# Tail of the second feed-forward pass: per-tile output stores, final sum of the last tile on VectorE, and a later mask transpose

A Trainium2 kernel in raw Bass, reviewed for correctness before it was run.

## The reference

~~~python
import numpy as np
import jax
import jax.numpy as jnp
def _softmax(x, axis=-1):
    return jax.nn.softmax(x, axis=axis)
def _gelu(x):
    return jax.nn.gelu(x, approximate=True)
def _silu(x):
    return jax.nn.silu(x)
def _sigmoid(x):
    return jax.nn.sigmoid(x)
def _layernorm(x, axis=-1, eps=1e-05):
    m = jnp.mean(x, axis=axis, keepdims=True)
    v = jnp.var(x, axis=axis, keepdims=True)
    return (x - m) / jnp.sqrt(v + eps)
def _scatter_add(tgt, idx, src, axis=0):
    return tgt.at[idx].add(src)
def _segment_sum(src, seg, n):
    return jax.ops.segment_sum(src, seg, n)
kernel_name = 'mk_macaron_d1_jaxref_r4_a49bb4'
def setup_inputs(seed: int=0):
    np.random.seed(seed)
    _w = jnp.asarray
    def _L0_attn_setup():
        import jax, jax.numpy as jnp
        import numpy as np
        B, T, D, H = (4, 512, 256, 16)
        HD = D // H
        EPS = 1e-05
        NEG = 10000000000.0
        key = jax.random.key(seed)
        k1, k2, k3 = jax.random.split(key, 3)
        return {'target': jax.random.normal(k1, (B, T, D), dtype=jnp.float32), 'w_qkv': jax.random.normal(k2, (D, 3 * D), dtype=jnp.float32) * 0.02, 'w_proj': jax.random.normal(k3, (D, D), dtype=jnp.float32) * (0.02 / np.sqrt(24.0)), 'b_proj': jnp.zeros((D,), dtype=jnp.float32), 'ln_gamma': jnp.ones((D,), dtype=jnp.float32), 'ln_beta': jnp.zeros((D,), dtype=jnp.float32)}
    _L0_attn_in = _L0_attn_setup()
    def _L0_ffn_setup():
        import jax, jax.numpy as jnp
        import numpy as np
        B, T, D_IN, D_OUT = (4, 512, 256, 256)
        N_EXPERTS, N_ACTIVE = (8, 2)
        key = jax.random.key(seed)
        k1, k2, k3, k4, k5 = jax.random.split(key, 5)
        s_in = 1.0 / np.sqrt(D_IN)
        x = jax.random.normal(k1, (B, T, D_IN), dtype=jnp.float32)
        w_router = jax.random.uniform(k2, (N_EXPERTS, D_IN), jnp.float32, -s_in, s_in)
        b_router = jax.random.uniform(k3, (N_EXPERTS,), jnp.float32, -s_in, s_in)
        w_experts = jax.random.uniform(k4, (N_EXPERTS, D_OUT, D_IN), jnp.float32, -s_in, s_in)
        b_experts = jax.random.uniform(k5, (N_EXPERTS, D_OUT), jnp.float32, -s_in, s_in)
        return {'x': x, 'w_router': w_router, 'b_router': b_router, 'w_experts': w_experts, 'b_experts': b_experts}
    _L0_ffn_in = _L0_ffn_setup()
    _d = {'L0_attn_target': _L0_attn_in['target'], 'L0_attn_w_qkv': _L0_attn_in['w_qkv'], 'L0_attn_w_proj': _L0_attn_in['w_proj'], 'L0_attn_b_proj': _L0_attn_in['b_proj'], 'L0_attn_ln_gamma': _L0_attn_in['ln_gamma'], 'L0_attn_ln_beta': _L0_attn_in['ln_beta'], 'L0_ffn_w_router': _L0_ffn_in['w_router'], 'L0_ffn_b_router': _L0_ffn_in['b_router'], 'L0_ffn_w_experts': _L0_ffn_in['w_experts'], 'L0_ffn_b_experts': _L0_ffn_in['b_experts']}
    _x0 = _d['L0_attn_target']
    _d['L0_attn_target'] = jax.random.normal(jax.random.fold_in(jax.random.key(seed), 1), (4, 1024, 256), dtype=_x0.dtype)
    del _x0
    return _d
def reference(L0_attn_target, L0_attn_w_qkv, L0_attn_w_proj, L0_attn_b_proj, L0_attn_ln_gamma, L0_attn_ln_beta, L0_ffn_w_router, L0_ffn_b_router, L0_ffn_w_experts, L0_ffn_b_experts):
    def _L0_attn_ref(target, w_qkv, w_proj, b_proj, ln_gamma, ln_beta):
        import jax, jax.numpy as jnp
        import numpy as np
        B, T, D, H = (4, 512, 256, 16)
        HD = D // H
        EPS = 1e-05
        NEG = 10000000000.0
        b, t, d = target.shape
        resid = target
        qkv = target @ w_qkv
        q, k, v = jnp.split(qkv, 3, axis=-1)
        q = q.reshape(b, t, H, HD).transpose(0, 2, 1, 3)
        k = k.reshape(b, t, H, HD).transpose(0, 2, 1, 3)
        v = v.reshape(b, t, H, HD).transpose(0, 2, 1, 3)
        scores = jnp.einsum('bhqd,bhkd->bhqk', q, k) * (1.0 / np.sqrt(HD))
        causal = (jnp.arange(t)[:, None] >= jnp.arange(t)[None, :]).astype(scores.dtype)
        scores = scores * causal - (1.0 - causal) * NEG
        attn = jax.nn.softmax(scores, axis=-1)
        out = jnp.einsum('bhqk,bhkd->bhqd', attn, v)
        out = out.transpose(0, 2, 1, 3).reshape(b, t, d)
        proj = out @ w_proj + b_proj
        x = proj + resid
        mu = jnp.mean(x, axis=-1, keepdims=True)
        var = jnp.var(x, axis=-1, keepdims=True)
        return (x - mu) * jax.lax.rsqrt(var + EPS) * ln_gamma + ln_beta
    def _L0_ffn_ref(x, w_router, b_router, w_experts, b_experts):
        import jax, jax.numpy as jnp
        import numpy as np
        B, T, D_IN, D_OUT = (4, 512, 256, 256)
        N_EXPERTS, N_ACTIVE = (8, 2)
        gamma = jax.nn.softmax(jnp.einsum('btd,ed->bte', x, w_router) + b_router, axis=-1)
        _, expert_ids = jax.lax.top_k(gamma, N_ACTIVE)
        mask = (expert_ids[..., None] == jnp.arange(N_EXPERTS)).any(axis=-2)
        y_all = jnp.einsum('btd,eod->bteo', x, w_experts) + b_experts
        y = jnp.einsum('bte,bteo->bto', mask.astype(x.dtype), y_all)
        return y
    x = L0_attn_target
    x = x + 0.5 * _L0_ffn_ref(_layernorm(x, axis=-1), L0_ffn_w_router, L0_ffn_b_router, L0_ffn_w_experts, L0_ffn_b_experts)
    x = x + _L0_attn_ref(_layernorm(x, axis=-1), L0_attn_w_qkv, L0_attn_w_proj, L0_attn_b_proj, L0_attn_ln_gamma, L0_attn_ln_beta)
    x = x + 0.5 * _L0_ffn_ref(_layernorm(x, axis=-1), L0_ffn_w_router, L0_ffn_b_router, L0_ffn_w_experts, L0_ffn_b_experts)
    return x
_drawn_inputs = setup_inputs
def setup_inputs(seed=0):
    import zlib
    import numpy as np
    out = dict(_drawn_inputs(seed))
    spreads = {'L0_attn_b_proj': (0.0, 0.1),
     'L0_attn_ln_gamma': (1.0, 0.2),
     'L0_attn_ln_beta': (0.0, 0.1)}
    factors = {'L0_attn_w_qkv': 8.0, 'L0_attn_w_proj': 8.0}
    for name, (base, spread) in spreads.items():
        noise = np.random.default_rng([zlib.crc32(name.encode()), seed]).standard_normal(out[name].shape)
        drawn = base * np.exp(spread * noise) if base else spread * noise
        out[name] = jnp.asarray(drawn.astype(out[name].dtype))
    for name, factor in factors.items():
        out[name] = (out[name] * factor).astype(out[name].dtype)
    return out
~~~

## The kernel before

This version passed the check below.

Parts that the change does not touch are left out, as marked.

~~~python
from contextlib import ExitStack
import concourse.bass as bass
import numpy as np
from concourse import mybir
F32 = mybir.dt.float32
F32R = mybir.dt.float32r
BF16 = mybir.dt.bfloat16
ALU = mybir.AluOpType
ACT = mybir.ActivationFunctionType
AX = mybir.AxisListType
ds = bass.ds
P = 128
BATCH, SEQ, D = 4, 1024, 256
TOK = BATCH * SEQ
NT = TOK // P
DK = D // P
NE = 8
HEADS, HD = 16, 16
CH = 512
TPC = CH // P
NCH = TOK // CH
EPS = 1e-5
GH = 4
HGS = HEADS // GH
NG = BATCH * HGS
KT = SEQ // P
SLOT = 32
SCALE = HD ** -0.5
MASKED = -1.0e30
ROWS = 6 * HD
MROWS = ROWS + 3
PARTS = ((0, 3), (3, 2), (5, 1))
EPIECES = NE * D // CH
WBANKS = 1 + EPIECES * DK
FIRST = (16, 23, 34, 35)
CREDIT = 8
INVERT_AT = 30
MAXIMA = (3, 3, 2, 3, 5, 4, 4, 3, 4, 3, 4, 1)
LAST_MAXIMA = (3, 3, 2, 2, 3, 3, 3, 3, 2, 1, 0, 0)
MAXIMUM_FIRST = (1, 1, 1, 1, 0, 0, 1, 1, 1, 0, 0, 1)
BEHIND = -2
PRODUCTS = ((0, 0), (1, 2), (3, 1), (6, 1), (8, 2), (8, 1), (0, 0), (7, 2), (8, 1), (0, 0), (2, 1), (0, 1))
def at(events):
    return max(events, 0) + CREDIT if isinstance(events, int) else events + CREDIT
class Group:
    def __init__(self, turn, u):
# ... lines 47 to 54 left out
def build(nc, x, w_qkv, w_proj, b_proj, ln_gamma, ln_beta, w_router, b_router, w_experts, b_experts, out):
# ... lines 56 to 58 left out
    s.q_parts = nc.dram_tensor("q_parts", (3, D, TOK), BF16).ap()
    s.k_parts = nc.dram_tensor("k_parts", (3, D, TOK), BF16).ap()
    s.att_num = nc.dram_tensor("att_num", (D, TOK), F32).ap()
    s.att_rec = nc.dram_tensor("att_rec", (HEADS, TOK), F32).ap()
# ... lines 63 to 66 left out
    s.w_router, s.b_router, s.b_experts = w_router, b_router.rearrange("(e a) -> e a", a=1), b_experts
    s.b_proj, s.ln_gamma, s.ln_beta = (row.rearrange("(a d) -> a d", a=1).broadcast_to([P, D])
                                       for row in (b_proj, ln_gamma, ln_beta))
    with ExitStack() as ctx:
        def sb(name, shape, dt=F32, scope=ctx):
            return scope.enter_context(nc.sbuf_tensor(name, shape, dt))
        s.xs = sb("xs", [P, NT, D])
        s.ln2 = sb("ln2", [P, NT, 2])
        s.ident = sb("ident", [P, P])
# ... lines 76 to 89 left out
        s.banks = [ctx.enter_context(nc.psum_tensor(f"bank{n}", [P, CH], F32)) for n in range(8)]
# ... lines 91 to 116 left out
def ffn(nc, s, ctx, a, first):
    tag = "a" if first else "c"
    offset = s.behind_v if first else s.v_at
    def sb(name, shape, dt=F32):
        nonlocal offset
        here, size = offset, int(np.prod(shape[1:])) * (2 if dt == BF16 else 4)
        offset += -(-size // 32) * 32
        return nc.alloc_sbuf_tensor_at(f"{tag}_{name}", shape, dt, offset=here)
    every = []
    def sem(name):
        every.append(ctx.enter_context(nc.semaphore(f"{tag}_{name}")))
        return every[-1]
    q = Signals()
    if first:
        def once(name):
            return ctx.enter_context(nc.semaphore(name))
# ... lines 133 to 137 left out
        q.w_turned, q.w_hi, q.w_lo, q.wqk_hi, q.wqk_lo = once("w_turned"), once("w_hi"), once("w_lo"), once("wqk_hi"), once("wqk_lo")
    q.normed_stats, q.normed_aggr, q.std_done = sem("normed_stats"), sem("normed_aggr"), sem("std_done")
    q.rstd_done, q.norm_ready, q.xh_ready = sem("rstd_done"), sem("norm_ready"), sem("xh_ready")
    q.turned, q.hi_ready, q.lo_ready = sem("turned"), sem("hi_ready"), sem("lo_ready")
    q.router_done, q.logits_ready, q.logits_turned = sem("router_done"), sem("logits_ready"), sem("logits_turned")
    q.logits_copied, q.rank_step, q.mask_ready = sem("logits_copied"), sem("rank_step"), sem("mask_ready")
    q.mask_zero, q.mask_turned, q.maskt_ready = sem("mask_zero"), sem("mask_turned"), sem("maskt_ready")
    q.bias_done, q.bias_ready = sem("bias_done"), sem("bias_ready")
    q.ffn_bank, q.combined, q.x_ready = sem("ffn_bank"), sem("combined"), sem("x_ready")
    q.apart = sem("apart")
    if first:
        q.st2, q.aggr2, q.std2, q.rstd2, q.norm2 = sem("st2"), sem("aggr2"), sem("std2"), sem("rstd2"), sem("norm2")
        q.xh2_ready, q.turned2, q.hi2_ready, q.lo2_ready = sem("xh2_ready"), sem("turned2"), sem("hi2_ready"), sem("lo2_ready")
        q.v_bank, q.v_ready, q.qk_bank = sem("v_bank"), sem("v_ready"), sem("qk_bank")
        q.qk_hi, q.qk_rest, q.qk_mid, q.qk_lo = sem("qk_hi"), sem("qk_rest"), sem("qk_mid"), sem("qk_lo")
        q.stored = s.qk_stored = [sem(f"stored{j}") for j in range(4)]
    else:
        q.num_loaded0, q.num_loaded1, q.att_ready = sem("num_loaded0"), sem("num_loaded1"), sem("att_ready")
        q.proj_bank, q.resid_ready, q.resid_bias, q.xa_ready = sem("proj_bank"), sem("resid_ready"), sem("resid_bias"), sem("xa_ready")
        q.st3, q.aggr3, q.std3, q.rstd3, q.norm3 = sem("st3"), sem("aggr3"), sem("std3"), sem("rstd3"), sem("norm3")
        q.y_ready, q.scaled, q.x_shifted, q.x2_ready = sem("y_ready"), sem("scaled"), sem("x_shifted"), sem("x2_ready")
        q.written = sem("written")
    if first:
        xt = [[sb(f"xt{par}{n}", [P, DK, CH], F32R) for n in range(2)] for par in range(2)]
        s.wqk = [sb(f"wqk{n}", [P, DK, 2 * D], F32R) for n in range(2)]
        s.wv = [sb(f"wv{n}", [P, DK, D], F32R) for n in range(2)]
    else:
        num = [sb(f"num{par}", [P, DK, CH]) for par in range(2)]
        rec = [sb(f"rec{par}", [P, DK, CH]) for par in range(2)]
        att = [sb(f"att{par}", [P, DK, CH]) for par in range(2)]
        resid = sb("resid", [P, TPC, D])
        residb = sb("residb", [P, TPC, D])
        xb = sb("xb", [P, TPC, D])
        xa = sb("xa", [P, TPC, D])
        yn = sb("yn", [P, TPC, D])
        yg = sb("yg", [P, TPC, D])
        st3, mv3, std3, ln3 = sb("st3", [P, TPC, 6]), sb("mv3", [P, TPC, 2]), sb("std3", [P, TPC, 1]), sb("ln3", [P, TPC, 2])
    st = sb("st", [P, TPC, 6])
    mv = sb("mv", [P, TPC, 2])
    std = sb("std", [P, TPC, 1])
    ln = sb("ln", [P, TPC, 2])
    xh = sb("xh", [P, TPC, D])
    if not first:
        xt = [[sb(f"xt0{n}", [P, DK, CH], F32R) for n in range(2)]]
    logits_t = sb("logits_t", [NE, CH])
    logits = sb("logits", [P, TPC * NE])
    gt = sb("gt", [P, TPC * NE, NE])
    eq = sb("eq", [P, TPC * NE, NE])
    wins = sb("wins", [P, TPC * NE, NE])
    rank = sb("rank", [P, TPC * NE])
    mask = [sb(f"mask{par}", [P, TPC, 32], BF16) for par in range(2)]
    mask_t = [sb(f"mask_t{par}", [P, P], BF16) for par in range(2)]
    if not first:
        xt.append([sb(f"xt1{n}", [P, DK, CH], F32R) for n in range(2)])
    ybias = [sb(f"ybias{pair}", [P, 2, D]) for pair in range(2)]
    acc = [[sb(f"acc{par}{n}", [P, D]) for n in range(2)] for par in range(2)]
    if first:
        ring, pb, pt, pr = [a.ms[2], a.es[2], *a.os], a.ms[1], a.es[0:2], a.ms[0]
    else:
        ring, pb, pt, pr = [*a.es, a.os[0]], a.os[1], a.ms[0:2], a.ms[2]
    pr_b = pr[:, 0:P // 2].bitcast(BF16)
    if first:
# ... lines 200 to 210 left out
    pairs = 2
    last_slot = NCH if first else NCH - 1
    def slots(engine, slot):
        slot(0, 0, 0)
        with engine.Fori(0, pairs) as i:
            for u in range(1, 3):
                slot(2 * i + u, u % 2, i + u // 2)
        for c in range(1 + 2 * pairs, last_slot + 1):
            slot(c, c % 2, c // 2)
    def takes_first(c, n):
        return first and isinstance(c, int) and c == NCH - 1 and n < FIRST[0] // TPC
    def exists(c):
        return not isinstance(c, int) or 0 <= c < NCH
    def tiles(c):
        return ds(TPC * c, TPC)
    def norm_stats(dve, src, m, st_, mv_, n_st, n_ag):
# ... lines 227 to 234 left out
    def norm_scale(dve, m, mv_, out_ln, n_rc, n_rd):
        dve.wait_ge(n_rc, at(m + 1))
        dve.scalar_tensor_tensor(out=out_ln[:, :, 1:2], in0=mv_[:, :, 0:1], scalar=-1.0, in1=out_ln[:, :, 0:1],
                                 op0=ALU.mult, op1=ALU.mult).then_inc(n_rd, 1)
    def inverse_std(act, m, mv_, log_, out_ln, n_ag, n_lg, n_rc):
        act.wait_ge(n_ag, at(m + 1))
        act.activation(log_[:], mv_[:, :, 1:2], ACT.Ln, bias=s.eps[:, 0:1]).then_inc(n_lg, 1)
        act.wait_ge(n_lg, at(m + 1))
        act.activation(out_ln[:, :, 0:1], log_[:], ACT.Exp, scale=-0.5).then_inc(n_rc, 1)
    def normalize(act, dst, src, ln_, done):
        for t in range(TPC):
            last = act.activation(dst[:, t, :], src(t), ACT.Identity, scale=ln_(t, 0), bias=ln_(t, 1))
        last.then_inc(done, 1)
    def row(c, t):
        return ds(TPC * c + t, 1)
    def xs_tile(m):
        return lambda t: s.xs[:, row(m, t), :].rearrange("p a d -> p (a d)")
    def ln2_of(m):
        return lambda t, n: s.ln2[:, row(m, t), n:n + 1].rearrange("p a b -> p (a b)")
    def transpose_chunk(dst, src):
        for h in range(DK):
            for t in range(TPC):
                last = nc.tensor.transpose(dst[h][:, t * P:(t + 1) * P], src[:, t, h * P:(h + 1) * P], s.ident[:])
        return last
    def pair_product(out_, w, wcols, xv, xcols, x_moves):
# ... lines 260 to 265 left out
    def ring_wait(pe, c, i):
        if i >= 4:
            pe.wait_ge(q.combined, at(32 * c + 2 * (i - 3) if exists(c) else 32 * NCH))
            if not exists(c):
                pe.wait_ge(q.qk_rest, at(4 * (c - 2) + (i - 16) + 1))
        else:
            pe.wait_ge(q.combined, at(32 * (c - 1) + 2 * (13 + i)))
            if first:
                pe.wait_ge(q.qk_rest, at(4 * (c - 2) + i + 1))
    def sync(sp):
        if first:
            def load_x(n, lo, hi):
                sp.dma_start(s.xs[:, lo * TPC:hi * TPC, :], s.x_in[:, lo * TPC:hi * TPC, :]).then_inc(q.x_in[n], 16)
            load_x(0, 0, 1)
            per = NE * DK // EPIECES
# ... lines 281 to 288 left out
            for t in range(TPC):
                for n in range(3):
                    at_row = 32 * t + NE * n
                    sp.dma_start(s.bias_rows[at_row:at_row + NE, t, :], be_part[:, n, :]).then_inc(q.bias_placed, 16)
            load_x(2, 2, NCH)
            sp.dma_start(s.wp[:], s.w_proj).then_inc(q.later_in, 16)
            sp.dma_start(s.bproj[:], s.b_proj).then_inc(q.later_in, 16)
# ... lines 296 to 304 left out
                sp.dma_start(rec[par][:, h, :], rows).then_inc(loaded, 16)
        def store_parts(m):
            for j in range(4):
                dst = (s.q_parts, s.k_parts)[j // 2]
                sp.wait_ge(q.qk_lo, at(4 * m + j + 1))
                sp.dma_start(dst[:, (j % 2) * P:(j % 2 + 1) * P, ds(CH * m, CH)].rearrange("a p n -> p a n"),
                             part[j][:]).then_inc(q.stored[j], 16)
        def slot(c, par, nth):
            if first:
                if isinstance(c, int) and c == NCH:
                    sp.wait_ge(q.ffn_bank, at(16 * NCH))
                    a.load(sp, Group(0, 1))
                if isinstance(c, int) and c == NCH - 2:
                    for j in range(4):
                        sp.wait_ge(q.stored[j], at(16 * (SEQ // CH)))
                    a.load(sp, Group(0, 0))
                if exists(c - 1):
                    store_parts(c - 1)
            else:
                if exists(c + 3):
                    load_attention(c + 3, 1 - par)
                sp.wait_ge(q.x_ready, at(TPC * c + TPC))
                sp.dma_start(s.out[:, tiles(c), :], s.xs[:, tiles(c), :]).then_inc(q.written, 16)
        if not first:
            def lead(early, block):
                if (early, block) == (1, 0):
                    sp.wait_ge(a.v_copied, at(NG))
                    for u in range(3):
                        sp.wait_ge(a.stored[u], at(16 * GH * HGS))
                        sp.wait_ge(a.rec_stored[u], at(16 * GH * HGS))
                    load_attention(0, 0)
                    load_attention(1, 1)
                if (early, block) == (0, -1):
                    load_attention(2, 0)
            a.sync(sp, lead)
        slots(sp, slot)
        if first:
            sp.wait_ge(q.later_in, 16 * 4)
        else:
            sp.wait_ge(q.written, at(16 * NCH))
    def gpsimd(pool):
        if first:
            pool.memset(s.ident[:], 0.0).then_inc(q.consts, 1)
            pool.memset(s.before[:], 1.0).then_inc(q.consts, 1)
            pool.memset(s.eps[:], EPS).then_inc(q.consts, 1)
            pool.wait_ge(q.consts, 3)
            pool.affine_select(out=s.ident[:], in_=s.ident[:], compare_op=ALU.not_equal, fill=1.0, base=0,
                               pattern=[[-1, P]], channel_multiplier=1).then_inc(q.consts, 1)
            pool.memset(s.bias_rows[:], 0.0).then_inc(q.bias_zero, 1)
            before = s.before[:].rearrange("p (t e) f -> p t e f", e=NE)
            pool.affine_select(out=before, in_=before, compare_op=ALU.is_gt, fill=0.0, base=0,
                               pattern=[[0, TPC], [1, NE], [-1, NE]], channel_multiplier=0).then_inc(q.consts, 1)
        def clear_masks():
            for par in range(2):
                pool.memset(mask[par][:], 0.0).then_inc(q.mask_zero, 1)
        def add_tiles(c, which):
            for t in which:
                pool.wait_ge(q.combined, at(8 * (TPC * c + t) + 8))
                pool.sem_inc(q.apart, 1)
                pool.tensor_tensor(s.xs[:, row(c, t), :].rearrange("p a d -> p (a d)"), acc[t % 2][0][:],
                                   acc[t % 2][1][:], ALU.add).then_inc(q.x_ready, 1)
        def low_parts(m):
            for j in range(4):
# ... lines 368 to 370 left out
        def add_bias(m):
            pool.wait_ge(q.resid_ready, at(m + 1))
            pool.wait_ge(q.xa_ready, at(2 * m))
            wide = s.bproj[:].unsqueeze(1).broadcast_to([P, TPC, D])
            pool.tensor_tensor(residb[:], resid[:], wide, ALU.add).then_inc(q.resid_bias, 1)
        def shift_x(m):
            pool.wait_ge(q.x2_ready, at(m))
            pool.sem_inc(q.apart, 1)
            pool.tensor_tensor(xb[:], s.xs[:, tiles(m), :], s.beta[:].unsqueeze(1).broadcast_to([P, TPC, D]),
                               ALU.add).then_inc(q.x_shifted, 1)
        def affine_add(m):
            pool.wait_ge(q.y_ready, at(m + 1))
            pool.tensor_tensor(yg[:], yn[:], s.gamma[:].unsqueeze(1).broadcast_to([P, TPC, D]),
                               ALU.mult).then_inc(q.scaled, 1)
            pool.wait_ge(q.scaled, at(m + 1))
            pool.wait_ge(q.x_shifted, at(m + 1))
            pool.sem_inc(q.apart, 1)
            pool.tensor_tensor(s.xs[:, tiles(m), :], yg[:], xb[:], ALU.add).then_inc(q.x2_ready, 1)
        def slot(c, par, nth):
            if first:
                if exists(c):
                    add_tiles(c, range(TPC))
                if exists(c - 1):
                    low_parts(c - 1)
                if isinstance(c, int) and c == NCH - 2:
                    a.ready_group0(pool)
            else:
                if exists(c + 2):
                    affine_add(c + 2)
                add_tiles(c, (0, 1))
                if exists(c + 3):
                    add_bias(c + 3)
                    shift_x(c + 3)
                add_tiles(c, (2, 3))
        if first:
            clear_masks()
        else:
            def lead(early, block):
                if (early, block) == (0, 1):
                    clear_masks()
                if (early, block) == (1, 4):
                    pool.wait_ge(a.expd, at(a.nexp * (NG - 2)))
                    shift_x(0)
                    add_bias(0)
                if (early, block) == (0, 0):
                    add_bias(1)
                if (early, block) == (0, 4):
                    shift_x(1)
            a.gpsimd(pool, lead)
            add_bias(2)
            shift_x(2)
        slots(pool, slot)
        if first:
            pool.wait_ge(q.qk_bank, at(4 * NCH))
    def scalar(act):
        def weights_hi(banks):
            for k in banks:
                act.wait_ge(q.w_turned, k + 1)
                if k == 0:
                    src, dst = ring[0][:, 0:DK * NE], s.wr[0][:].rearrange("p k e -> p (k e)")
                else:
                    n, half = divmod(k - 1, DK)
                    src, dst = ring[k % 4][:], s.we[0][:, half, n * CH:(n + 1) * CH]
                act.activation(dst, src, ACT.Copy).then_inc(q.w_hi, 1)
        def split_hi(m, par):
            act.wait_ge(q.turned, at(m + 1))
# ... lines 437 to 447 left out
        def bias_out(c, pair):
            act.wait_ge(q.bias_done, at(2 * c + pair + 1))
            act.wait_ge(q.combined, at(8 * (TPC * (c - 1) + 2 * pair + 2)))
            act.activation(ybias[pair][:].rearrange("p t d -> p (t d)"), pb[:], ACT.Copy).then_inc(q.bias_ready, 1)
        def spread(m):
# ... lines 453 to 459 left out
        def norm2(m):
            inverse_std(act, m, mv2, std2, s.ln2[:, tiles(m), :], q.aggr2, q.std2, q.rstd2)
            act.wait_ge(q.norm2, at(m + 1))
            act.wait_ge(q.turned2, at(m))
# ... lines 464 to 479 left out
        def qk_hi(m, j):
            act.wait_ge(q.qk_bank, at(4 * m + j + 1))
            act.wait_ge(q.stored[j], at(16 * m))
            act.activation(part[j][:, 0, :], ring[j][:], ACT.Copy).then_inc(q.qk_hi, 1)
        def qk_mid(m, j):
            act.wait_ge(q.qk_rest, at(4 * m + j + 1))
# ... lines 486 to 498 left out
        def slot(c, par, nth):
            if exists(c):
                bias_out(c, 0)
            if first and exists(c - 1):
                norm2(c - 1)
            if not first and exists(c + 2):
                norm3(c + 2)
            if exists(c + 1):
# ... lines 507 to 510 left out
            if first and exists(c - 1):
                split2(c - 1)
            if not first and exists(c + 3):
                residual(c + 3)
            if exists(c + 2):
# ... lines 516 to 574 left out
        if first:
            for j in range(4):
                act.wait_ge(q.stored[j], at(16 * NCH))
    def tensor(pe):
        def turn(m):
            pe.wait_ge(q.xh_ready, at(m + 1))
            if first:
                pe.wait_ge(q.v_ready, at(2 * (m - 2)))
            elif isinstance(m, int):
                pe.wait_ge(q.xa_ready, at(2 * min(m + 2, NCH)))
            else:
                pe.wait_ge(q.xa_ready, at(2 * (m + 2)))
# ... lines 587 to 594 left out
            pe.sem_inc(q.apart, 1)
            for t in range(TPC):
                last = nc.tensor.transpose(pr[:, t * NE:(t + 1) * NE], logits_t[:, t * P:(t + 1) * P],
                                           s.ident[0:NE, 0:NE])
            last.then_inc(q.logits_turned, 1)
        def turn_mask(m, par):
            pe.wait_ge(q.mask_ready, at(m + 1))
            nc.tensor.transpose(pr_b[:], mask[par][:].rearrange("p t e -> p (t e)"),
                                s.ident_b[:]).then_inc(q.mask_turned, 1)
        def bias(c, par, pair):
            pe.wait_ge(q.maskt_ready, at(c + 1))
            pe.wait_ge(q.bias_ready, at(2 * c + pair))
            for i in range(2):
                last = nc.tensor.matmul(pb[:, i * D:(i + 1) * D], mask_t[par][:], s.bias_rows[:, 2 * pair + i, :],
                                        start=True, stop=True)
            last.then_inc(q.bias_done, 1)
        def experts(c, par, t, which=range(4)):
            for n in which:
                ring_wait(pe, c, 4 * t + n)
                pair_product(ring[n][:], s.we, slice(n * CH, (n + 1) * CH), xt[par], slice(t * P, (t + 1) * P),
                             False).then_inc(q.ffn_bank, 1)
                if (t, n) == (TPC - 1, 2) and exists(c + 1):
                    turn_mask(c + 1, 1 - par)
                if takes_first(c, n):
                    if (t, n) == (0, 0):
                        pe.wait_ge(a.consts, at(2))
                        pe.wait_ge(q.maskt_ready, at(NCH))
                    a.first_scores(pe, FIRST[0] // TPC * t + n, FIRST[0] // TPC * t + n + 1)
        def turn2(m):
            pe.wait_ge(q.xh2_ready, at(m + 1))
            pe.wait_ge(q.lo_ready, at(2 * min(m + 3, NCH) if isinstance(m, int) else 2 * (m + 3)))
            pe.wait_ge(q.v_ready, at(2 * m))
            transpose_chunk(pt, xh2).then_inc(q.turned2, 1)
        def values(m):
            pe.wait_ge(q.lo2_ready, at(m + 1))
            for pair in range(2):
                for i in range(2):
                    t = 2 * pair + i
                    last = pair_product(pt[pair][:, i * D:(i + 1) * D], s.wv, slice(0, D), xt2r, slice(t * P, (t + 1) * P),
                                        False)
                last.then_inc(q.v_bank, 1)
        def queries_keys(m, c):
            pe.wait_ge(q.lo2_ready, at(m + 1))
            for j in range(4):
                ring_wait(pe, c, 16 + j)
                pair_product(ring[j][:], s.wqk, slice(j * P, (j + 1) * P), xt2r, slice(0, CH),
                             True).then_inc(q.qk_bank, 1)
        def project(m, par, pairs=(0, 1)):
            pe.wait_ge(q.att_ready, at(m + 1))
            pe.wait_ge(q.lo_ready, at(2 * (m - 1) if not isinstance(m, int) or m > 1 else 0))
            pe.wait_ge(q.xa_ready, at(2 * m))
            for pair in pairs:
# ... lines 647 to 652 left out
        def slot(c, par, nth):
            if not first and exists(c + 2) and not (isinstance(c, int) and c == 0):
                project(c + 2, par)
            if first and isinstance(c, int) and c == 0:
                experts(0, 0, 0, (0, 1))
                turn_mask(0, 0)
# ... lines 659 to 670 left out
            if exists(c + 1):
                router(c + 1, 1 - par)
            if first and not exists(c):
                pe.wait_ge(q.bias_ready, at(2 * NCH))
                pe.wait_ge(q.qk_rest, at(4 * (NCH - 1)))
                a.first_scores(pe, FIRST[0], FIRST[1])
            if first and exists(c - 1):
                turn2(c - 1)
            if first and not exists(c):
                a.first_scores(pe, FIRST[1], FIRST[2])
            if exists(c):
                bias(c, par, 1)
                experts(c, par, 2)
            if exists(c + 1):
                turn_logits(c + 1)
            if first and not exists(c):
                a.first_scores(pe, FIRST[2], FIRST[3])
                pe.wait_ge(a.mread, at(FIRST[3]))
# ... lines 689 to 693 left out
        def turn_weights(banks):
            for k in banks:
                if k >= 4:
                    pe.wait_ge(q.w_lo, k - 3)
                if k == 0:
                    pe.wait_ge(q.router_in, 2 * 16)
                    for h in range(DK):
                        last = nc.tensor.transpose(ring[0][:, h * NE:(h + 1) * NE], wr_in[:, h * P:(h + 1) * P],
                                                   s.ident[0:NE, 0:NE])
                else:
                    n, half = divmod(k - 1, DK)
                    pe.wait_ge(q.experts_in[n], 16)
                    for i in range(4):
                        last = nc.tensor.transpose(ring[k % 4][:, i * P:(i + 1) * P],
                                                   we_in[:, 4 * n + i, half * P:(half + 1) * P], s.ident[:])
                last.then_inc(q.w_turned, 1)
# ... lines 710 to 741 left out
        if first:
            pe.wait_ge(q.v_ready, at(2 * NCH))
            pe.wait_ge(q.qk_rest, at(4 * NCH))
    def vector(dve):
        def weights_lo(banks):
            for k in banks:
                dve.wait_ge(q.w_hi, k + 1)
                if k == 0:
                    src = ring[0][:, 0:DK * NE]
                    hi, lo = (w[:].rearrange("p k e -> p (k e)") for w in s.wr)
                else:
                    n, half = divmod(k - 1, DK)
                    src = ring[k % 4][:]
                    hi, lo = (w[:, half, n * CH:(n + 1) * CH] for w in s.we)
                dve.tensor_tensor(lo, src, hi.bitcast(F32), ALU.subtract).then_inc(q.w_lo, 1)
# ... lines 757 to 765 left out
        def norm(m):
            if first and isinstance(m, int) and m <= 2:
                dve.wait_ge(q.x_in[m], 16)
                dve.sem_inc(q.apart, 1)
            if not first:
                dve.wait_ge(q.x2_ready, at(m + 1))
                dve.sem_inc(q.apart, 1)
# ... lines 773 to 775 left out
        def norm2(m):
            dve.wait_ge(q.x_ready, at(TPC * m + TPC))
            dve.sem_inc(q.apart, 1)
            norm_stats(dve, xs_tile(m), m, st2, mv2, q.st2, q.aggr2)
            norm_scale(dve, m, mv2, s.ln2[:, tiles(m), :], q.rstd2, q.norm2)
        def split_lo(m, par):
            for h in range(DK):
# ... lines 783 to 791 left out
        def ranks(m, par):
            dve.wait_ge(q.logits_turned, at(m + 1))
            dve.tensor_copy(logits[:], pr[:, 0:TPC * NE]).then_inc(q.logits_copied, 1)
            dve.wait_ge(q.logits_copied, at(m + 1))
            other = logits[:].rearrange("p (t e) -> p t e", e=NE).unsqueeze(2).broadcast_to([P, TPC, NE, NE])
            own = logits[:].unsqueeze(2).broadcast_to([P, TPC * NE, NE])
            wide = lambda a: a[:].rearrange("p (t e) f -> p t e f", e=NE)
            own4 = own.rearrange("p (t e) f -> p t e f", e=NE)
            dve.tensor_tensor(wide(eq), other, own4, ALU.is_equal).then_inc(q.rank_step, 1)
            dve.tensor_tensor(wide(gt), other, own4, ALU.is_gt).then_inc(q.rank_step, 1)
            dve.wait_ge(q.rank_step, at(5 * m + 1))
            dve.tensor_tensor(wins[:], eq[:], s.before[:], ALU.mult).then_inc(q.rank_step, 1)
            dve.wait_ge(q.rank_step, at(5 * m + 3))
            dve.tensor_tensor(eq[:], wins[:], gt[:], ALU.add).then_inc(q.rank_step, 1)
            dve.wait_ge(q.rank_step, at(5 * m + 4))
            dve.tensor_reduce(rank[:], eq[:], AX.X, ALU.add).then_inc(q.rank_step, 1)
            dve.wait_ge(q.rank_step, at(5 * m + 5))
            dve.wait_ge(q.mask_zero, at(2))
            dve.wait_ge(q.mask_turned, at(m - 1))
            copies = rank[:].rearrange("p (t e) -> p t e", e=NE).unsqueeze(2).broadcast_to([P, TPC, 3, NE])
            dve.tensor_scalar(mask[par][:, :, 0:3 * NE].rearrange("p t (a e) -> p t a e", e=NE), copies,
                              2.0, 0.5, ALU.is_lt, ALU.mult).then_inc(q.mask_ready, 1)
        def combine(c, par, t):
            done = 8 * (TPC * c + t)
            for n in range(4):
                dve.wait_ge(q.ffn_bank, at(16 * c + 4 * t + n + 1))
                if n == 0:
                    dve.wait_ge(q.bias_ready, at(2 * c + t // 2 + 1))
                    dve.wait_ge(q.mask_ready, at(c + 1))
                    dve.wait_ge(q.x_ready, at(TPC * c + t - 1))
                for i in range(2):
                    dst = acc[t % 2][i]
                    if n:
                        dve.wait_ge(q.combined, at(done + 2 * (n - 1) + i + 1))
                        base = dst[:]
                    else:
                        base = (ybias[t // 2][:, t % 2, :], xs_tile(c)(t))[i]
                    dve.scalar_tensor_tensor(out=dst[:], in0=ring[n][:, i * D:(i + 1) * D],
                                             scalar=mask[par][:, t, 2 * n + i:2 * n + i + 1], in1=base,
                                             op0=ALU.mult, op1=ALU.add).then_inc(q.combined, 1)
                if takes_first(c, n):
                    a.first_reads(dve, FIRST[0] // TPC * t + n, FIRST[0] // TPC * t + n + 1)
        def qk_rests(m):
            for j in range(4):
                dve.wait_ge(q.qk_hi, at(4 * m + j + 1))
                dve.wait_ge(q.qk_lo, at(4 * m + j - 1))
                dve.tensor_tensor(rest[j % 2][:], ring[j][:], part[j][:, 0, :], ALU.subtract).then_inc(q.qk_rest, 1)
        def attended(m, par, nth):
            dve.wait_ge((q.num_loaded0, q.num_loaded1)[par], at(16 * 3 * (nth + 1)))
            dve.wait_ge(q.proj_bank, at(2 * (m - 1)))
            dve.tensor_tensor(att[par][:], num[par][:], rec[par][:], ALU.mult).then_inc(q.att_ready, 1)
        def add_both(m):
            dve.wait_ge(q.resid_bias, at(m + 1))
            dve.wait_ge(q.y_ready, at(m))
            for pair in range(2):
                dve.wait_ge(q.proj_bank, at(2 * m + pair + 1))
                dve.tensor_tensor(xa[:, 2 * pair:2 * pair + 2, :], pt[pair][:].rearrange("p (t d) -> p t d", d=D),
                                  residb[:, 2 * pair:2 * pair + 2, :], ALU.add).then_inc(q.xa_ready, 1)
        def stats3(m):
            dve.wait_ge(q.xa_ready, at(2 * m + 2))
# ... lines 852 to 857 left out
        def slot(c, par, nth):
            if first and exists(c - 1):
                norm2(c - 1)
            if first and not exists(c):
                a.first_reads(dve, FIRST[0], FIRST[1])
            if not first and exists(c + 2):
                add_residual(c + 2)
                scale3(c + 2)
# ... lines 866 to 869 left out
            if exists(c):
                combine(c, par, 1)
            if not first and exists(c + 3):
                attended(c + 3, 1 - par, nth + 1 + par)
            if exists(c):
# ... lines 875 to 877 left out
            if first and exists(c - 1):
                split2(c - 1)
            if first and not exists(c):
                a.first_reads(dve, FIRST[1], FIRST[3])
            if exists(c + 2):
# ... lines 883 to 905 left out
        else:
            def scale_tiles(dst, src, ln_, done):
                for t in range(TPC):
                    last = dve.tensor_scalar(dst[:, t, :], src(t), ln_[:, t, 0:1], ln_[:, t, 1:2], ALU.mult, ALU.add)
                last.then_inc(done, 1)
            def sublayer(m):
                dve.wait_ge(q.norm3, at(m + 1))
# ... lines 913 to 915 left out
                dve.wait_ge(q.y_ready, at(m + 1))
                dve.tensor_tensor(yg[:], yn[:], s.gamma[:].unsqueeze(1).broadcast_to([P, TPC, D]),
                                  ALU.mult).then_inc(q.scaled, 1)
                dve.wait_ge(q.scaled, at(m + 1))
                dve.wait_ge(q.x_shifted, at(m + 1))
                dve.sem_inc(q.apart, 1)
                dve.tensor_tensor(s.xs[:, tiles(m), :], yg[:], xb[:], ALU.add).then_inc(q.x2_ready, 1)
            def lead(early, block):
                if (early, block) == (1, 22):
# ... lines 925 to 928 left out
                if (early, block) == (0, 0):
# ... lines 930 to 941 left out
                    dve.sem_inc(q.apart, 1)
                    scale_tiles(resid, xs_tile(2), s.ln2[:, tiles(2), :], q.resid_ready)
                if (early, block) == (0, 2):
                    ranks(0, 0)
# ... lines 946 to 968 left out
def paced(exps, maxima, maximum_first):
    steps, done = [], 0
    for n in range(exps):
        due = [done + k for k in range(maxima - done) if (done + k + 1 - maximum_first) * exps <= n * maxima]
        steps += [True] * len(due) + [False]
        done += len(due)
    return steps + [True] * (maxima - done)
def exp_units():
    return [[range(c, c + CH // width) for c in range(0, GH, CH // width)] for _, _, _, width in key_blocks()]
def attention(nc, s, ctx):
# ... lines 979 to 995 left out
    def sem(name):
        every.append(ctx.enter_context(nc.semaphore(f"b_{name}")))
# ... lines 998 to 1136 left out
    def sync(sp, lead):
# ... lines 1138 to 1150 left out
        def store_inverse(g):
            tok = (g.n // HGS) * SEQ
            sp.wait_ge(inverted, at(g.n + 1))
            for c in range(GH):
                dst = s.att_rec[ds((g.n % HGS) * GH + c, 1), ds(tok, SEQ)].rearrange("a (p n) -> (a p) n", p=SLOT)
                sp.dma_start(dst, rcp[g.u][SLOT * c:SLOT * (c + 1), :]).then_inc(rec_stored[g.u], 16)
        place_maxima(Group(0, 0))
        for one in s.qk_stored:
            sp.wait_ge(one, at(16 * NCH))
        def slot(g):
            if exists(g + 2):
# ... lines 1162 to 1299 left out
INPUTS = ("L0_attn_target", "L0_attn_w_qkv", "L0_attn_w_proj", "L0_attn_b_proj", "L0_attn_ln_gamma", "L0_attn_ln_beta",
          "L0_ffn_w_router", "L0_ffn_b_router", "L0_ffn_w_experts", "L0_ffn_b_experts")
def kernel(**inputs):
# ... lines 1303 to 1307 left out
    for name in INPUTS:
        a = np.ascontiguousarray(inputs[name])
        arrays[name] = a
        args.append(nc.dram_tensor(name, a.shape, mybir.dt.from_np(a.dtype), kind="ExternalInput").ap())
    out = nc.dram_tensor("out", (BATCH, SEQ, D), F32, kind="ExternalOutput").ap()
# ... lines 1313 to 1316 left out
~~~

## The change

The change shortens the end of the kernel. In the last slot of the second feed-forward pass, each of the four output tiles is stored as soon as it is ready, instead of one store for the whole chunk. The last tile no longer goes through GpSimd for its closing add: VectorE adds the two partial accumulators while the last expert product is still running, then folds in the last two experts and writes `s.xs` directly. In the second pass the mask transpose for the next chunk also moves behind the last expert product, so that it does not hold that product back.

~~~diff
--- before.py
+++ after.py
@@ -155,9 +155,9 @@
         q.num_loaded0, q.num_loaded1, q.att_ready = sem("num_loaded0"), sem("num_loaded1"), sem("att_ready")
         q.proj_bank, q.resid_ready, q.resid_bias, q.xa_ready = sem("proj_bank"), sem("resid_ready"), sem("resid_bias"), sem("xa_ready")
         q.st3, q.aggr3, q.std3, q.rstd3, q.norm3 = sem("st3"), sem("aggr3"), sem("std3"), sem("rstd3"), sem("norm3")
         q.y_ready, q.scaled, q.x_shifted, q.x2_ready = sem("y_ready"), sem("scaled"), sem("x_shifted"), sem("x2_ready")
-        q.written = sem("written")
+        q.written, q.closing = sem("written"), sem("closing")
     if first:
         xt = [[sb(f"xt{par}{n}", [P, DK, CH], F32R) for n in range(2)] for par in range(2)]
         s.wqk = [sb(f"wqk{n}", [P, DK, 2 * D], F32R) for n in range(2)]
         s.wv = [sb(f"wv{n}", [P, DK, D], F32R) for n in range(2)]
@@ -170,8 +170,9 @@
         xb = sb("xb", [P, TPC, D])
         xa = sb("xa", [P, TPC, D])
         yn = sb("yn", [P, TPC, D])
         yg = sb("yg", [P, TPC, D])
+        total = yg[:, 0, :]
         st3, mv3, std3, ln3 = sb("st3", [P, TPC, 6]), sb("mv3", [P, TPC, 2]), sb("std3", [P, TPC, 1]), sb("ln3", [P, TPC, 2])
     st = sb("st", [P, TPC, 6])
     mv = sb("mv", [P, TPC, 2])
     std = sb("std", [P, TPC, 1])
@@ -322,10 +323,15 @@
                     store_parts(c - 1)
             else:
                 if exists(c + 3):
                     load_attention(c + 3, 1 - par)
-                sp.wait_ge(q.x_ready, at(TPC * c + TPC))
-                sp.dma_start(s.out[:, tiles(c), :], s.xs[:, tiles(c), :]).then_inc(q.written, 16)
+                if isinstance(c, int) and c == last_slot:
+                    for t in range(TPC):
+                        sp.wait_ge(q.x_ready, at(TPC * c + t + 1))
+                        sp.dma_start(s.out[:, row(c, t), :], s.xs[:, row(c, t), :]).then_inc(q.written, 16)
+                else:
+                    sp.wait_ge(q.x_ready, at(TPC * c + TPC))
+                    sp.dma_start(s.out[:, tiles(c), :], s.xs[:, tiles(c), :]).then_inc(q.written, 16)
         if not first:
             def lead(early, block):
                 if (early, block) == (1, 0):
                     sp.wait_ge(a.v_copied, at(NG))
@@ -340,9 +346,9 @@
         slots(sp, slot)
         if first:
             sp.wait_ge(q.later_in, 16 * 4)
         else:
-            sp.wait_ge(q.written, at(16 * NCH))
+            sp.wait_ge(q.written, at(16 * (NCH - 1 + TPC)))
     def gpsimd(pool):
         if first:
             pool.memset(s.ident[:], 0.0).then_inc(q.consts, 1)
             pool.memset(s.before[:], 1.0).then_inc(q.consts, 1)
@@ -400,9 +406,9 @@
                 add_tiles(c, (0, 1))
                 if exists(c + 3):
                     add_bias(c + 3)
                     shift_x(c + 3)
-                add_tiles(c, (2, 3))
+                add_tiles(c, (2,) if isinstance(c, int) and c == last_slot else (2, 3))
         if first:
             clear_masks()
         else:
             def lead(early, block):
@@ -612,9 +618,9 @@
             for n in which:
                 ring_wait(pe, c, 4 * t + n)
                 pair_product(ring[n][:], s.we, slice(n * CH, (n + 1) * CH), xt[par], slice(t * P, (t + 1) * P),
                              False).then_inc(q.ffn_bank, 1)
-                if (t, n) == (TPC - 1, 2) and exists(c + 1):
+                if (t, n) == (TPC - 1, 2 if first else 3) and exists(c + 1):
                     turn_mask(c + 1, 1 - par)
                 if takes_first(c, n):
                     if (t, n) == (0, 0):
                         pe.wait_ge(a.consts, at(2))
@@ -812,16 +818,28 @@
             dve.tensor_scalar(mask[par][:, :, 0:3 * NE].rearrange("p t (a e) -> p t a e", e=NE), copies,
                               2.0, 0.5, ALU.is_lt, ALU.mult).then_inc(q.mask_ready, 1)
         def combine(c, par, t):
             done = 8 * (TPC * c + t)
+            closes = not first and isinstance(c, int) and (c, t) == (last_slot, TPC - 1)
             for n in range(4):
+                if closes and n == 3:
+                    dve.wait_ge(q.combined, at(done + 6))
+                    dve.tensor_tensor(total[:], acc[t % 2][0][:], acc[t % 2][1][:], ALU.add).then_inc(q.closing, 1)
                 dve.wait_ge(q.ffn_bank, at(16 * c + 4 * t + n + 1))
                 if n == 0:
                     dve.wait_ge(q.bias_ready, at(2 * c + t // 2 + 1))
                     dve.wait_ge(q.mask_ready, at(c + 1))
                     dve.wait_ge(q.x_ready, at(TPC * c + t - 1))
                 for i in range(2):
                     dst = acc[t % 2][i]
+                    if closes and n == 3:
+                        dve.wait_ge(q.closing, at(i + 1))
+                        last = s.xs[:, row(c, t), :].rearrange("p a d -> p (a d)")
+                        dve.scalar_tensor_tensor(out=(dst[:], last)[i], in0=ring[n][:, i * D:(i + 1) * D],
+                                                 scalar=mask[par][:, t, 2 * n + i:2 * n + i + 1],
+                                                 in1=(total[:], acc[t % 2][0][:])[i],
+                                                 op0=ALU.mult, op1=ALU.add).then_inc((q.closing, q.x_ready)[i], 1)
+                        continue
                     if n:
                         dve.wait_ge(q.combined, at(done + 2 * (n - 1) + i + 1))
                         base = dst[:]
                     else:
~~~

## The check

The check is the build for the chip, then a run in the instruction-level simulator with its race detector on. The run must end, and the outputs must be finite and agree with the reference within bounds. The ways it can end:

A. it passes
B. a data race: two accesses to the same memory (SBUF, PSUM or DRAM) that nothing orders, a PSUM bank conflict among them
C. a semaphore race: a wait that different increments can meet, or an increment or clear that is not ordered with a wait and can change what the wait sees
D. deadlock or hang: instructions wait on each other for ever, whether the build finds the cycle, the simulator stops, or the run times out
E. NaN or inf turns up in an output or on the way
F. wrong values: finite, but they differ from the reference by more than the check allows
G. a read of memory that was never written or still holds another tile's data, or an access out of bounds
H. the build refuses the kernel: no space, an operand or instruction that the hardware rules do not allow, or a check of the builder such as low-precision accumulation
I. the chip stops the program with an error

## The review, before the run

**Slot and counts.** `NCH` is 8, so `last_slot` is 7 in the second pass. Slots 1 to 4 come from the `Fori` and slots 5 to 7 are Python ints, so `isinstance(c, int) and c == last_slot` picks exactly slot 7 on SP, GpSimd and VectorE. Stores number 7 + 4 = 11, which matches `at(16 * (NCH - 1 + TPC))`. That wait takes the full total, so the completion order of the DMAs does not matter.

**`combined`.** It now ends at 254 instead of 256. The closing sum waits for `done + 6` = 254, which is met. The largest visible waits of the other engines in slot 7 are 248 (`ring_wait` with i = 15, and GpSimd for t = 2) and 224 (`bias_out`). No visible wait needs 256.

**`closing`.** Apart from the credit, only VectorE increments it, and only VectorE waits on it. Value 1 orders the `total` sum before `acc[1][0]` is overwritten, and value 2 orders `acc[1][0]` before the final read. It comes from `sem(...)`, so it joins `every` like the other credited semaphores.

**`total` on `yg[:, 0, :]`.** The last GpSimd use of `yg` is `affine_add(7)` in slot 5, which ends by incrementing `x2_ready`. VectorE's `norm(7)` waits for `x2_ready` at 8, so the space is free.

**`xs` row (7, 3).** Its earlier readers lie upstream of the logits and mask that VectorE has already waited for. The n = 0 read is covered by `combined`.

**`turn_mask` after (3, 3).** That product needs `combined` at 32c + 24, which is all of `combine(c, 2)`, where the old place needed 32c + 22. No wait on the mask lies between those two counts, so no cycle appears. The ring banks and `pr` are different banks, and the order of the visible PE writes into `pr` is unchanged.

**Operands and numerics.** Each `scalar_tensor_tensor` has one PSUM tensor input, and its `in0`, `in1` and `out` are fp32. Only the order of the sum changes.

**Least trusted: `x_ready` in slot 7.** It used to be raised by GpSimd alone, in program order. Now GpSimd raises it for t = 0, 1, 2 (counts 29, 30, 31 before the credit), and VectorE raises it for t = 3 through `then_inc((q.closing, q.x_ready)[i], 1)`. SP waits on each intermediate value: `sp.wait_ge(q.x_ready, at(TPC * c + t + 1))`.

What orders VectorE's increment after GpSimd's third one? The only `x_ready` wait in `combine(7, ·, 3)` is `at(TPC * c + t - 1)`, which is 30. That covers tiles 0 and 1, the earlier user of `acc[1]`. It does not cover tile 2, which GpSimd adds from `acc[0]`.

The other waits of t = 3 are `ffn_bank`, `bias_ready`, `mask_ready`, `combined` and `closing`. They lead to PE, ScalarE and VectorE, and none goes through GpSimd's add of tile 2. PE's `ring_wait` looks at `combined`, not `x_ready`.

A legal order is therefore: `x_ready` stands at 30, GpSimd is late with tile 2, VectorE finishes tile 3 and raises it to 31. SP's wait for tile 2 passes and the DMA reads `xs` row (7, 2) while GpSimd may still be writing it.

In likely timing GpSimd wins, since one add of 256 columns faces nine VectorE instructions, so the values would probably be right. The wait for 31 can still be met by either of two unordered increments, which a race detector should refuse. The same gap could instead be reported as a data race on the `xs` row. Waiting on VectorE for `x_ready` at 31 before the closing write, or a separate semaphore for the last tile, would close it.

By contrast, `x2_ready` and `scaled`, which two engines also raise, appear to be handed over through other waits.

Chances: A 17%, B 10%, C 64%, D 4%, E 1%, F 1%, G 1%, H 2%, I 0%.

Forecast: C.

## The result

The version failed with a semaphore race.

~~~text
SemaphoreRace: DVE (I-15717) increments semaphore 216:c_x_ready from 39 to 40 and is not ordered after SP (I-1029)'s wait for it >= 39, which can be met by Pool (I-2009) (incremented it to 39) and also by this update: on hardware the wait may pass after either.
~~~

## The repair

A later version passed the same check. Against the failing version:

~~~diff
--- before.py
+++ after.py
@@ -320,19 +320,22 @@
                         sp.wait_ge(q.stored[j], at(16 * (SEQ // CH)))
                     a.load(sp, Group(0, 0))
                 if exists(c - 1):
                     store_parts(c - 1)
             else:
                 if exists(c + 3):
                     load_attention(c + 3, 1 - par)
                 if isinstance(c, int) and c == last_slot:
                     for t in range(TPC):
-                        sp.wait_ge(q.x_ready, at(TPC * c + t + 1))
+                        if t < TPC - 1:
+                            sp.wait_ge(q.x_ready, at(TPC * c + t + 1))
+                        else:
+                            sp.wait_ge(q.closing, at(3))
                         sp.dma_start(s.out[:, row(c, t), :], s.xs[:, row(c, t), :]).then_inc(q.written, 16)
                 else:
                     sp.wait_ge(q.x_ready, at(TPC * c + TPC))
                     sp.dma_start(s.out[:, tiles(c), :], s.xs[:, tiles(c), :]).then_inc(q.written, 16)
         if not first:
             def lead(early, block):
                 if (early, block) == (1, 0):
                     sp.wait_ge(a.v_copied, at(NG))
                     for u in range(3):
@@ -831,19 +834,19 @@
                     dve.wait_ge(q.x_ready, at(TPC * c + t - 1))
                 for i in range(2):
                     dst = acc[t % 2][i]
                     if closes and n == 3:
                         dve.wait_ge(q.closing, at(i + 1))
                         last = s.xs[:, row(c, t), :].rearrange("p a d -> p (a d)")
                         dve.scalar_tensor_tensor(out=(dst[:], last)[i], in0=ring[n][:, i * D:(i + 1) * D],
                                                  scalar=mask[par][:, t, 2 * n + i:2 * n + i + 1],
                                                  in1=(total[:], acc[t % 2][0][:])[i],
-                                                 op0=ALU.mult, op1=ALU.add).then_inc((q.closing, q.x_ready)[i], 1)
+                                                 op0=ALU.mult, op1=ALU.add).then_inc(q.closing, 1)
                         continue
                     if n:
                         dve.wait_ge(q.combined, at(done + 2 * (n - 1) + i + 1))
                         base = dst[:]
                     else:
                         base = (ybias[t // 2][:, t % 2, :], xs_tile(c)(t))[i]
                     dve.scalar_tensor_tensor(out=dst[:], in0=ring[n][:, i * D:(i + 1) * D],
                                              scalar=mask[par][:, t, 2 * n + i:2 * n + i + 1], in1=base,
                                              op0=ALU.mult, op1=ALU.add).then_inc(q.combined, 1)
~~~

## Which parts matter

Each of these was run through the same check:

- only the part of the repair at lines 329 to 329 (from `sp.wait_ge(q.x_ready, at(TPC * c + t + 1))`) of the failing version: failed with a semaphore race, as before
- only the part of the repair at lines 840 to 840 (from `op0=ALU.mult, op1=ALU.add).then_inc((q.closing, q.x_ready)[i], 1)`) of the failing version: deadlocked ("DeadlockException: Deadlock detected! / simulate(): machine quiescent with 5 timeline(s) still parked — deadlock: /   core 0 I-1031: parked on SemWait { wait: SyncWait { sync_type: semaphore, id: 216, ant_name: Some("c_x_ready"), wait_mode: sem_ge_imm, wait_value: Some(40), wait_reg: None }, receive_overhead_ns: 0 }")

## Why

The fault is that two engines raise `c_x_ready` in the last slot without a full order between them, while SP waits on the values in between.

In the last slot `c` is 7 and `TPC` is 4, and `at()` adds the `CREDIT` of 8. SP's line `sp.wait_ge(q.x_ready, at(TPC * c + t + 1))` therefore waits for 37, 38, 39 and 40 for tiles 0 to 3.

GpSimd raises the semaphore for tiles 0, 1 and 2, because the change gives it `add_tiles(c, (2,) if ... else (2, 3))`. Those increments bring it to 37, 38 and 39. VectorE raises it once for tile 3, through `then_inc((q.closing, q.x_ready)[i], 1)` with `i` equal to 1.

Before it works on tile 3, VectorE waits with `dve.wait_ge(q.x_ready, at(TPC * c + t - 1))`, which is 38. That places VectorE's increment after GpSimd's first two, but not after its third. From 38, either engine can be the one that brings the value to 39.

This is what the message says. SP's wait for 39 was met by Pool, VectorE's update took the value from 39 to 40, and that update "is not ordered after SP (I-1029)'s wait". In the simulated run GpSimd did come first; the checker objects to the other legal order. In that order SP could store row (7, 2) before GpSimd's add of tile 2 had completed.

By the same count the waits for 37 and 38 are not open to VectorE's update, since VectorE itself has already seen 38. The wait for 40 needs all four increments, whichever order they come in. So, by the printed waits, the two-engine count is harmful only because the store was split and SP now waits on an intermediate value. A single wait for 40 with two engines incrementing would have had no such ambiguity (not run).

The repair has two edits, and both are needed. `.then_inc(q.closing, 1)` takes VectorE off `x_ready`, so in this slot only GpSimd, in its program order, raises that semaphore. The new branch `sp.wait_ge(q.closing, at(3))` lets SP wait for tile 3 on VectorE's own semaphore: the `total` sum gives 1, `i` equal to 0 gives 2, and the write of the `xs` row gives 3. Each semaphore now has one incrementing engine in this slot. That is a cure, since SP's wait for 39 can now be met only by GpSimd's add of tile 2.

The runs of the parts agree. With only the SP edit, VectorE still raises `x_ready` and the run fails with a semaphore race as before. By count that version would also lack an increment, since `closing` stops at 2 while SP asks for 3, but the race is what was reported.

With only the VectorE edit, `x_ready` stops at 39. In code order SP's fourth wait, I-1031 for 40, comes after the three tile waits. No instruction is left that would raise the semaphore to 40: GpSimd's `add_tiles` ends at tile 2, and VectorE's last write now raises `closing`. SP stays parked there: the deadlock message shows I-1031 parked on 40 without naming its engine, and in the printed code only SP waits for that value.

The moved `turn_mask`, the 11 expected stores and the placing of `total` in `yg` play no part; the repair leaves them alone. The evidence does not show whether the late-GpSimd order would ever occur, nor what the other four parked timelines wait for.

## On a chip

It could do harm: if GpSimd were late with tile 2, SP's wait could pass on VectorE's increment and the DMA could store row (7, 2) without the last feed-forward contribution. This rests on the code, on the tool's words "on hardware the wait may pass after either", and on the Trainium skill's "Trainium Architecture — The Big Picture", which has engines running in parallel and synchronised only through semaphores. How often that order would come about is not shown; in the simulated run GpSimd was first.

## The review in hindsight

The review was right, and the deciding step was to ask "What orders VectorE's increment after GpSimd's third one?" and then to put numbers on the only `x_ready` wait in `combine(7, ·, 3)`. It found 30, which covers tiles 0 and 1 but not tile 2. With the credit added 30 is 38, and SP's wait for tile 2, 31 before the credit, is the tool's 39.

It also expected GpSimd to win in practice, and the message agrees: Pool brought the value to 39 and VectorE's update went from 39 to 40.

Of its two suggested cures, a separate semaphore for the last tile is in effect what the repair does, by reusing `closing`. The other, a VectorE wait for 31 before the closing write, was not run. The review left a chance for a data race on the same `xs` row; the checker reported the semaphore race.

## What to carry to other kernels

When one increment of a shared counter is moved to another engine, list every wait on that counter and ask, for each value, which increments could be the one that meets it. A wait for the full total is indifferent to the order of the increments; a wait for an intermediate value is not. Splitting one store into several, each with its own wait, turns a total into intermediate values, so it needs this check anew. When the moved increment gets its own semaphore, move the waiter in the same edit: here either half alone failed, once with the race and once with a deadlock.
